# A change to a kernel

A Trainium2 kernel in Tile for eight cores. Each change is traced through the code before it is run; then its result is given, and at the end why.

## The inputs

From the reference program:

~~~python
kernel_name = 'mk_xattn_ffn_d1_seqx_r8_5beb38'
~~~

The reference program's inputs, by name, type and shape, before any split over the cores:

~~~text
x: bfloat16 [4, 256, 512]
ctx_1024: bfloat16 [4, 64, 128]
mask_SxS2_ff0: bfloat16 [256, 64]
L0_ffn_w1: bfloat16 [1792, 512]
L0_ffn_w1_scale: bfloat16 [14, 4]
L0_ffn_w3: bfloat16 [1792, 512]
L0_ffn_w3_scale: bfloat16 [14, 4]
L0_ffn_w2: bfloat16 [512, 1792]
L0_ffn_w2_scale: bfloat16 [4, 14]
~~~

## The kernel

This version passes the check below.

~~~python
import concourse.bass as bass
import concourse.tile as tile
from concourse import mybir
_PAIR = ("core_a", "core_b")
def input_shard_spec():
    return {
        "x": (_PAIR, "hbm", None),
        "ctx_1024": (_PAIR, None, None),
        "mask_SxS2_ff0": ("hbm", None),
        "L0_ffn_w1": ("hbm", _PAIR),
        "L0_ffn_w1_scale": ("hbm", _PAIR),
        "L0_ffn_w3": ("hbm", _PAIR),
        "L0_ffn_w3_scale": ("hbm", _PAIR),
        "L0_ffn_w2": (_PAIR, "hbm"),
        "L0_ffn_w2_scale": (_PAIR, "hbm"),
    }
def kernel(tc, ins, outs):
    nc = tc.nc
    bf = mybir.dt.bfloat16
    f32 = mybir.dt.float32
    A = mybir.AluOpType
    F = mybir.ActivationFunctionType
    X = mybir.AxisListType.X
    out = outs[0]
    NB = 7
    groups = [list(range(8))]
    with tc.sbuf_pool(name="sb", bufs=1) as sb, tc.psum_pool(name="ps", bufs=1) as ps:
        x_sb = sb.tile([128, 512], bf, name="x_sb")
        msk = sb.tile([128, 2, 64], bf, name="msk")
        ctx2 = sb.tile([128, 128], bf, name="ctx2")
        w1_sb = sb.tile([128, NB, 128], bf, name="w1_sb")
        w3_sb = sb.tile([128, NB, 128], bf, name="w3_sb")
        w2_sb = sb.tile([128, NB, 128], bf, name="w2_sb")
        scl = sb.tile([128, 3, NB], bf, name="scl")
        scf = sb.tile([128, 3, NB], f32, name="scf")
        ident = sb.tile([128, 128], bf, name="ident")
        esel = sb.tile([8, 8, 64], bf, name="esel")
        cr = sb.tile([64, 8, 4, 16], bf, name="cr")
        bmask = sb.tile([128, 8], f32, name="bmask")
        wt13 = sb.tile([128, 2, NB, 128], bf, name="wt13")
        wt2 = sb.tile([128, NB, 128], bf, name="wt2")
        all13 = sb.tile([128, 8, 2 * NB * 128], bf, name="all13")
        all2 = sb.tile([128, 8, NB * 128], bf, name="all2")
        y_sb = sb.tile([128, 512], bf, name="y_sb")
        all_y = sb.tile([128, 8, 512], bf, name="all_y")
        nc.sync.dma_start(out=x_sb[:], in_=ins["x"][:, :, :].flatten_outer_dims())
        c2d = ins["ctx_1024"][:, :, :].flatten_outer_dims()
        nc.scalar.dma_start(out=ctx2[0:64, :], in_=c2d)
        nc.scalar.dma_start(out=ctx2[64:128, :], in_=c2d)
        nc.scalar.dma_start(out=msk[:, 0, :], in_=ins["mask_SxS2_ff0"][:, :])
        nc.scalar.dma_start(out=msk[:, 1, :], in_=ins["mask_SxS2_ff0"][:, :])
        nc.sync.dma_start(out=w1_sb[:], in_=ins["L0_ffn_w1"][:, :].rearrange("(n p) k -> p n k", p=128))
        nc.sync.dma_start(out=w3_sb[:], in_=ins["L0_ffn_w3"][:, :].rearrange("(n p) k -> p n k", p=128))
        nc.sync.dma_start(out=w2_sb[:], in_=ins["L0_ffn_w2"][:, :].rearrange("p (n k) -> p n k", n=NB))
        for i, k in enumerate(("L0_ffn_w1_scale", "L0_ffn_w3_scale", "L0_ffn_w2_scale")):
            nc.scalar.dma_start(out=scl[:, i, :], in_=ins[k][:, :].flatten().partition_broadcast(128))
        nc.gpsimd.memset(ident[:], 0.0)
        nc.gpsimd.affine_select(out=ident[:], in_=ident[:], pattern=[[-1, 128]], compare_op=A.not_equal,
                                fill=1.0, base=0, channel_multiplier=1)
        nc.gpsimd.memset(esel[:], 0.0)
        nc.gpsimd.affine_select(out=esel[:], in_=esel[:], pattern=[[-1, 8], [0, 64]], compare_op=A.not_equal,
                                fill=-1.0, base=0, channel_multiplier=1)
        nc.gpsimd.memset(bmask[:], 0.25)
        nc.gpsimd.affine_select(out=bmask[:], in_=bmask[:], pattern=[[-16, 8]], compare_op=A.is_ge,
                                fill=0.0, base=0, channel_multiplier=1)
        nc.gpsimd.affine_select(out=bmask[:], in_=bmask[:], pattern=[[16, 8]], compare_op=A.is_ge,
                                fill=0.0, base=15, channel_multiplier=-1)
        vb = sb.tile([128, 8, 34], bf, name="vb")
        nc.gpsimd.memset(vb[:], 0.0)
        nc.gpsimd.memset(vb[0:64, :, 32:33], 1.0)
        nc.gpsimd.memset(vb[64:128, :, 33:34], 1.0)
        neghalf = sb.tile([128, 1], f32, name="neghalf")
        nc.gpsimd.memset(neghalf[:], -0.5)
        with tc.collective(replica_groups=groups, shared_outs=[all13[:], all2[:], all_y[:]], sems=3) as cc:
            r13, r2, ry = cc.sems
            nc.vector.tensor_scalar(out=scf[:], in0=scl[:], scalar1=1.0, scalar2=None, op0=A.mult)
            def wprep(src, si, dst):
                pt = ps.tile([128, 8, 128], bf, tag="t", bufs=2, name="pt")
                for n in range(NB):
                    nc.tensor.transpose(pt[:, n, :], src[:, n, :], ident[:])
                nc.vector.tensor_tensor(out=dst, in0=pt[:, 0:NB, :],
                                        in1=scf[:, si, :].unsqueeze(2).broadcast_to([128, NB, 128]), op=A.mult)
            wprep(w1_sb, 0, wt13[:, 0, :, :])
            wprep(w3_sb, 1, wt13[:, 1, :, :])
            cc.remote_dma_broadcast_einops(all13[:], wt13[:].rearrange("p a n k -> p (a n k)"), remote_sem=r13,
                                           repeat="R p f -> S p R f")
            wprep(w2_sb, 2, wt2[:])
            cc.remote_dma_broadcast_einops(all2[:], wt2[:].rearrange("p n k -> p (n k)"), remote_sem=r2,
                                           repeat="R p f -> S p R f")
            def layernorm(src_parts, src, tag):
                n = len(src_parts)
                st = sb.tile([128, n, 6], f32, name="st" + tag)
                for i, s in enumerate(src_parts):
                    nc.vector.bn_stats(out=st[:, i, :], in_=s)
                mv = sb.tile([128, 2], f32, name="mv" + tag)
                nc.vector.bn_aggr(out=mv[:], in_=st[:])
                ve = sb.tile([128, 1], f32, name="ve" + tag)
                nc.gpsimd.tensor_scalar(out=ve[:], in0=mv[:, 1:2], scalar1=1e-5, scalar2=None, op0=A.add)
                rs = sb.tile([128, 1], f32, name="rs" + tag)
                nc.gpsimd.tensor_tensor(out=rs[:], in0=ve[:], in1=neghalf[:], op=A.pow)
                z = sb.tile([128, 512], bf, name="z" + tag)
                nc.vector.tensor_scalar(out=z[:], in0=src, scalar1=mv[:, 0:1], scalar2=rs[:],
                                        op0=A.subtract, op1=A.mult)
                pt = ps.tile([128, 8, 128], bf, tag="t", bufs=2, name="ptz")
                for c in range(4):
                    nc.tensor.transpose(pt[:, c, :], z[:, c * 128:(c + 1) * 128], ident[:])
                zT = sb.tile([128, 4, 128], bf, name="zT" + tag)
                nc.scalar.copy(out=zT[:], in_=pt[:, 0:4, :])
                return zT
            nc.vector.tensor_copy(out=cr[:], in_=ctx2[0:64, :].rearrange("p (g d) -> p g d", g=8)
                                  .unsqueeze(2).broadcast_to([64, 8, 4, 16]))
            ktp = ps.tile([128, 4, 64], f32, tag="t", bufs=2, name="ktp")
            for c in range(4):
                nc.tensor.matmul(ktp[:, c, :],
                                 cr[:, 2 * c:2 * c + 2, :, :],
                                 ident[0:64, 0:64], start=True, stop=True)
            kt = sb.tile([128, 4, 64], bf, name="kt")
            nc.scalar.copy(out=kt[:], in_=ktp[:])
            kb = sb.tile([128, 4, 8, 64], bf, name="kb")
            for j in range(8):
                nc.vector.tensor_scalar(out=kb[:, :, j, :], in0=kt[:], scalar1=bmask[:, j:j + 1], scalar2=None,
                                        op0=A.mult)
            nc.gpsimd.tensor_copy(out=vb[0:64, :, 0:16], in_=ctx2[0:64, :].rearrange("p (g d) -> p g d", g=8))
            nc.gpsimd.tensor_copy(out=vb[64:128, :, 16:32], in_=ctx2[64:128, :].rearrange("p (g d) -> p g d", g=8))
            qT = layernorm([x_sb[:]], x_sb[:], "a")
            mx = sb.tile([128, 32], bf, name="mx")
            p_sb = sb.tile([128, 4, 4, 128], bf, name="p_sb")
            x1 = sb.tile([128, 512], f32, name="x1")
            rc = sb.tile([128, 16, 2], f32, name="rc")
            at = sb.tile([128, 512], f32, name="at")
            pv = None
            for c in range(4):
                sc = ps.tile([128, 8, 64], f32, tag="sc", bufs=2, name="sc")
                nc.tensor.matmul(sc[:], ident[:], msk[:, 0, :].unsqueeze(1).broadcast_to([128, 8, 64]),
                                 start=True, stop=False)
                nc.tensor.matmul(sc[:], qT[:, c, :], kb[:, c, :, :], start=False, stop=True)
                st = ps.tile([128, 4, 128], f32, tag="st", bufs=2, name="stp")
                nc.vector.tensor_reduce(out=mx[:, c * 8:(c + 1) * 8], in_=sc[:], axis=X, op=A.max)
                mtp = ps.tile([8, 128], bf, tag="t", bufs=2, name="mtp")
                nc.tensor.transpose(mtp[:], mx[:, c * 8:(c + 1) * 8], ident[:])
                mt = sb.tile([8, 128], bf, tag="mt", bufs=2, name="mt")
                nc.vector.tensor_copy(out=mt[:], in_=mtp[:])
                for h in range(4):
                    nc.tensor.matmul(st[:, h, :], kb[:, c, 2 * h:2 * h + 2, :], qT[:, c, :], start=True, stop=False)
                    nc.tensor.matmul(st[:, h, :], msk[:], ident[:],
                                     start=False, stop=False)
                    nc.tensor.matmul(st[:, h, :], esel[:, 2 * h:2 * h + 2, :], mt[:],
                                     start=False, stop=True)
                nc.scalar.activation(out=p_sb[:, c, :, :], in_=st[:], func=F.Exp)
                if c % 2 == 0:
                    pv = ps.tile([128, 8, 34], f32, tag="pv", bufs=2, name="pv")
                for h in range(4):
                    k = (c % 2) * 4 + h
                    nc.tensor.matmul(pv[:, k, :], p_sb[:, c, h, :], vb[:, 2 * c + h // 2, :], start=True, stop=True)
                if c % 2 == 1:
                    hc = c // 2
                    nc.vector.reciprocal(out=rc[:, hc * 8:hc * 8 + 8, :], in_=pv[:, :, 32:34])
                    s = slice(hc * 256, hc * 256 + 256)
                    nc.vector.tensor_tensor(
                        out=at[:, s].rearrange("p (k j d) -> p k j d", k=8, j=2),
                        in0=pv[:, :, 0:32].rearrange("p k (j d) -> p k j d", j=2),
                        in1=rc[:, hc * 8:hc * 8 + 8, :].unsqueeze(3).broadcast_to([128, 8, 2, 16]), op=A.mult)
                    nc.vector.tensor_tensor(out=x1[:, s], in0=at[:, s], in1=x_sb[:, s], op=A.add)
            zT = layernorm([x1[:, 0:256], x1[:, 256:512]], x1[:], "b")
            cc.wait_inc(r13, 16, acquire=[all13[:]])
            cc.wait_inc(r2, 16, acquire=[all2[:]])
            hT = sb.tile([128, 14, 128], bf, name="hT")
            yp = ps.tile([128, 512], f32, tag="pv", bufs=2, name="yp")
            a13 = all13[:].rearrange("p r (a n k) -> p r a n k", a=2, n=NB)
            a2 = all2[:].rearrange("p (b h) (n k) -> p b h n k", h=2, n=NB)
            blocks = [list(range(i, min(i + 4, 14))) for i in range(0, 14, 4)]
            for bl in blocks:
                g = ps.tile([128, 4, 128], f32, tag="sc", bufs=2, name="g")
                u = ps.tile([128, 4, 128], f32, tag="st", bufs=2, name="u")
                for a, dst in ((0, g), (1, u)):
                    for j, ib in enumerate(bl):
                        for kb_ in range(4):
                            nc.tensor.matmul(dst[:, j, :], a13[:, 2 * kb_ + ib // NB, a, ib % NB, :], zT[:, kb_, :],
                                             start=kb_ == 0, stop=kb_ == 3)
                n = len(bl)
                sg = sb.tile([128, 4, 128], f32, tag="sg", bufs=2, name="sg")
                nc.scalar.activation(out=sg[:, 0:n, :], in_=g[:, 0:n, :], func=F.Silu)
                nc.vector.tensor_tensor(out=hT[:, bl[0]:bl[0] + n, :], in0=u[:, 0:n, :], in1=sg[:, 0:n, :], op=A.mult)
            for ib in range(14):
                nc.tensor.matmul(yp[:].rearrange("p (b k) -> p b k", b=4), hT[:, ib, :],
                                 a2[:, :, ib // NB, ib % NB, :], start=ib == 0, stop=ib == 13)
            nc.vector.tensor_tensor(out=y_sb[:], in0=yp[:], in1=x1[:], op=A.add)
            cc.remote_dma_broadcast_einops(all_y[:], y_sb[:], remote_sem=ry, repeat="R p f -> S p R f")
            cc.wait_inc(ry, 16, acquire=[all_y[:]])
        nc.sync.dma_start(out=out[:, :, :].flatten_outer_dims().rearrange("(r p) f -> p r f", p=128), in_=all_y[:])
~~~

## The check

Each version is built for the chip and then run in the instruction-level simulator with its race detector on. The run must end, and the outputs must be finite and agree with the reference within bounds. A version can fail by a data race, a semaphore race, a deadlock, NaN or inf, wrong values, a read of memory that it has not written, or a refusal by the build. The simulator fills memory that was never written with NaN and refuses most reads of bytes that still belong to an earlier tile. Tile gives a tile its slot at its first write; tiles of one tag take their slots in the order in which the code first writes them, while other ready work may be reordered; a deadlock over slots is found when the kernel is built.

## Change 1, to the kernel above

~~~diff
--- before.py
+++ after.py
@@ -1,6 +1,7 @@
 import concourse.bass as bass
 import concourse.tile as tile
 from concourse import mybir
+from concourse.replica_groups import CoreAddress, get_dma_mask_from_physical, logical_to_physical_core_id
 _PAIR = ("core_a", "core_b")
 def input_shard_spec():
     return {
@@ -184,7 +185,19 @@
             for ib in range(14):
                 nc.tensor.matmul(yp[:].rearrange("p (b k) -> p b k", b=4), hT[:, ib, :],
                                  a2[:, :, ib // NB, ib % NB, :], start=ib == 0, stop=ib == 13)
-            nc.vector.tensor_tensor(out=y_sb[:], in0=yp[:], in1=x1[:], op=A.add)
-            cc.remote_dma_broadcast_einops(all_y[:], y_sb[:], remote_sem=ry, repeat="R p f -> S p R f")
-            cc.wait_inc(ry, 16, acquire=[all_y[:]])
-        nc.sync.dma_start(out=out[:, :, :].flatten_outer_dims().rearrange("(r p) f -> p r f", p=128), in_=all_y[:])
+            nc.vector.tensor_tensor(out=all_y[:, 0, :], in0=yp[:], in1=x1[:], op=A.add)
+            for arm in tc.SwitchCoreId([mybir.EngineType.Pool, mybir.EngineType.SP], n=128):
+                rank = arm.logical % 8
+                tgt = CoreAddress.from_physical(logical_to_physical_core_id(arm.logical - rank, 0))
+                if rank != 0:
+                    mask = get_dma_mask_from_physical(arm.pa.phys, logical_to_physical_core_id(arm.logical - rank, 0))
+                    n = bin(mask).count("1")
+                    cc.remote_dma(all_y[:, rank, :], all_y[:, 0, :], remote_sem=ry, pid=tgt.pnc, routing_id=tgt.rid,
+                                  dma_engine_mask=mask)
+                else:
+                    tot = 0
+                    for r in range(1, 8):
+                        mask = get_dma_mask_from_physical(logical_to_physical_core_id(arm.logical + r, 0), arm.pa.phys)
+                        tot += bin(mask).count("1")
+                    cc.wait_inc(ry, tot, acquire=[all_y[:]])
+                    nc.sync.dma_start(out=out[:, :, :].flatten_outer_dims().rearrange("(r p) f -> p r f", p=128), in_=all_y[:])
~~~

### Trace

1. The diff, hunk by hunk.
 - Import hunk: brings in `CoreAddress`, `get_dma_mask_from_physical`, `logical_to_physical_core_id`.
 - The final add now writes `all_y[:, 0, :]` instead of `y_sb`. `yp` (tag `pv`) and `x1` are read as before.
 - `remote_dma_broadcast_einops(all_y, y_sb, ...)` and `wait_inc(ry, 16, ...)` go away.
 - A `SwitchCoreId` over Pool and SP with `n=128` is added. Arms with `rank != 0` issue one `remote_dma` into `all_y[:, rank, :]`. The rank 0 arm waits on `ry` for `tot` and then stores `out`.
 - The store of `out` moves inside the collective and inside the rank 0 arm.

2. Operands of the new add. `out=all_y[:, 0, :]` is 128 partitions by 512 bf16 in SBUF. `in0=yp[:]` is 128 by 512 fp32 in PSUM, 2048 bytes, one whole bank. `in1=x1[:]` is 128 by 512 fp32 in SBUF. That is one PSUM input and one SBUF input. The Trainium skill's PSUM page limits a VectorE instruction to at most one tensor input from PSUM, which holds. The output is in SBUF, so the 4-byte PSUM write rule does not apply. The element count is 512 on all three, and the dtype change is the one `y_sb` had. The operands are legal.

3. Space. `y_sb` is still declared but has no writer and no reader; nothing grows. By Tile's rule it would receive a slot only at a first write, which never comes. No read of `y_sb` remains, so no unwritten byte is read under that name.

4. Does the local write to `all_y[:, 0, :]` meet a remote write on the same bytes? Remote senders are ranks 1 to 7.
 - Rank 1 writes columns 512..1023 of the flattened row on the target, that is `all_y[:, 1, :]`.
 - Rank 4 writes `all_y[:, 4, :]`, columns 2048..2559.
 - Rank 7 writes `all_y[:, 7, :]`, columns 3584..4095.
 - The local add uses columns 0..511.
 No sender has rank 0, so on rank 0 the slices are disjoint. On ranks 1 to 7 no remote DMA lands in `all_y` at all, because `tgt` is always the core `arm.logical - rank`. The slices tile the row exactly once.

5. Is the send ordered after the add on its own core? The add writes `all_y[:, 0, :]` on VectorE, and `cc.remote_dma(all_y[:, rank, :], all_y[:, 0, :], ...)` names that slice as source. Tile tracks the read-after-write through the tile's access history and emits the wait, and an access inside a conditional block is traced too. No local line rewrites slot 0 afterwards. Ordered.

6. Is rank 0's buffer ready when a peer writes? `all_y` stays in `shared_outs`, is allocated with `bufs=1` and has its own name, so no earlier tile reuses its bytes. A sender reaches this point only after its FFN matmuls, which read `all13` and `all2` acquired by `wait_inc(r13, 16, ...)` and `wait_inc(r2, 16, ...)`. Those counts need data from all eight ranks, rank 0 included, so rank 0 has entered the collective before any y is sent. Nothing on rank 0 reads slots 1 to 7 before its own `ry` wait.

7. Semaphore arithmetic. In the passing code eight sources bring `r13` to 16, which is 2 per source if the sources share it evenly. In the new code the sender uses `mask = get_dma_mask_from_physical(arm.pa.phys, rank 0's physical id)`. The receiver sums `bin(mask).count("1")` over r = 1..7 with the first argument `logical_to_physical_core_id(arm.logical + r, 0)` and the second `arm.pa.phys`. For r = 1 the sender computes (phys of logical 1, phys of logical 0), and the receiver computes the same pair. For r = 4 and r = 7 the pairs match likewise, provided `arm.pa.phys` agrees with `logical_to_physical_core_id(arm.logical, 0)`. The DMA page of the Trainium skill says each participating engine's last descriptor posts a +1, which fits a total equal to the number of mask bits. With two bits each, `tot` is 14 and seven senders give 14. The sender's `n` is unused and harmless.

8. Can `ry` reach `tot` early? Only those seven sends name `ry`; `r13` and `r2` are separate. The wait is for the full total, so no increment substitutes for another sender's. An intermediate value wakes nobody. On ranks 1 to 7 `ry` is neither incremented nor waited on, so no core hangs there.

9. Is the store complete on rank 0? It reads `all_y[:]` after `wait_inc(ry, tot, acquire=[all_y[:]])`, and slot 0 comes from the vector add that Tile tracks. `rearrange("(r p) f -> p r f", p=128)` puts slot r in row block r, and sender `rank` filled slot `rank`. The order matches the old broadcast with "R p f -> S p R f". Values on rank 0 are as before.

10. Do the arms keep engines consistent? The switch lists Pool and SP. The store is `nc.sync`, thus SP. Which engine `cc.remote_dma` and `cc.wait_inc` use is not printed; the author's list implies Pool for them. Whether the builder accepts a local write to a shared output before its acquire, or collective calls in unequal arms, is likewise not printed and decides nothing here.

11. What of `out` on ranks 1 to 7? Before, all eight cores stored the whole result. Now only the rank 0 arm does, so seven cores leave their `out` unwritten if each holds its own. The check as stated requires outputs finite and matching, but no line says whether every core's copy is compared or one result is. If every copy is compared, the memory that was never written is NaN and the run fails that way. The code computes the target as the first core of each group, a deliberate gather to one reader, but the printed lines do not settle this.

12. Weighing. No data overlap, count mismatch or illegal operand was found. The riskiest new access is the store of `all_y` on rank 0, closed by `cc.wait_inc(ry, tot, acquire=[all_y[:]])` with matching mask counts. The main remaining doubt is the seven unwritten `out` copies, which would show as NaN; builder acceptance of the arms comes second. The forecast is a pass, with a substantial margin of doubt.

Verdict before the run: it passes the check (chance of passing: 56 in 100).

### Result

The version passed the check.

## Why change 1 passed

A near version read memory that it had not written, or went out of bounds:

~~~text
concourse.bass_interp.WorkerFailure: Worker process crashed during simulation: 3 (exit code 1), 4 (exit code 1), 5 (exit code 1), 6 (exit code 1), 7 (exit code 1), 8 (exit code 1)
Worker 3 raised RuntimeError: Attempt to read data for sbuf tensor all_y_117 (id: 22) accessed memory that's partially uninitialized
(The other workers' errors are in this exception's `raised`, and on stderr.)
~~~

From that version to this one:

~~~diff
--- before.py
+++ after.py
@@ -187,5 +187,5 @@
                                  a2[:, :, ib // NB, ib % NB, :], start=ib == 0, stop=ib == 13)
             nc.vector.tensor_tensor(out=all_y[:, 0, :], in0=yp[:], in1=x1[:], op=A.add)
-            for arm in tc.SwitchCoreId([mybir.EngineType.Pool], n=128):
+            for arm in tc.SwitchCoreId([mybir.EngineType.Pool, mybir.EngineType.SP], n=128):
                 rank = arm.logical % 8
                 tgt = CoreAddress.from_physical(logical_to_physical_core_id(arm.logical - rank, 0))
@@ -201,3 +201,3 @@
                         tot += bin(mask).count("1")
                     cc.wait_inc(ry, tot, acquire=[all_y[:]])
-        nc.sync.dma_start(out=out[:, :, :].flatten_outer_dims().rearrange("(r p) f -> p r f", p=128), in_=all_y[:])
+                    nc.sync.dma_start(out=out[:, :, :].flatten_outer_dims().rearrange("(r p) f -> p r f", p=128), in_=all_y[:])
~~~

The place most likely to break was the store of `all_y`. Only the rank 0 core ever receives slots 1 to 7; on the other cores the code writes just `all_y[:, 0, :]`, so `in_=all_y[:]` would read unwritten bytes there. What keeps this right is that `nc.sync.dma_start(out=out...)` stands inside the `else` arm, with SP added to `SwitchCoreId`.

The near version listed only Pool and put the store after the switch, so every core ran it. Its message, "all_y_117 ... partially uninitialized", is worker 3's; five other workers crashed too, with errors that are not printed. That fits seven cores holding one written slot of eight, though only six workers are listed; how workers map to ranks is not printed.

On rank 0 the store waits. By default `cc.wait_inc` holds no engine, but later accesses of its `acquire=[all_y[:]]` wait for the count, and a dependent inside an arm waits for that arm's `tot`. Sender and receiver take their masks from the same pair of physical ids, so `tot` should equal the bits of seven senders; the pass fits that. The deciding rule is the simulator's refusal of unwritten reads, from the message. The pass shows that the check accepts one storing arm per group; why is not printed.

On a chip. No chip run of this version is shown, and a pass in the simulator leaves that open.

The trace in hindsight. Steps 4 and 9 decided it: the slots are disjoint, and the store follows the wait. The trace did not say that moving the store into the arm keeps the other cores from reading unwritten slots; step 11 looked at `out` only.

Step 8 is false: "On ranks 1 to 7 `ry` is neither incremented nor waited on". By the settled facts the join pads the other arms up to the largest total, and announced counts are waited for at the kernel's end; its no-hang finding stands.

Step 10 guessed the engines of `cc.wait_inc`, which by default executes nothing. The result settles the doubt of step 11 (the check accepts the seven cores that do not store) and that of step 12 (the builder takes the unequal arms).

To carry over. When a broadcast to all cores becomes a gather to one, check that each read of slots that only one core receives, and that the other cores have not written, runs only on that core, as here inside the arm that announces the count.
